# A change to a kernel

A Trainium2 kernel in raw Bass. Each change is traced through the code before it is run; then its result is given, and at the end why.

## The inputs

The reference program's inputs, by name, type and shape:

~~~text
x: float32 [3125, 16]
src: int32 [100000]
dst: int32 [100000]
edge_attr_16: float32 [100000, 16]
L0_gnn_W1_l: float32 [16, 32]
L0_gnn_b1: float32 [32]
L0_gnn_W1_r: float32 [16, 32]
L0_gnn_W2_l: float32 [32, 16]
L0_gnn_b2: float32 [16]
L0_gnn_W2_r: float32 [32, 16]
L1_gnn_W1: float32 [16, 32]
L1_gnn_b1: float32 [32]
L1_gnn_W2: float32 [32, 64]
L1_gnn_b2: float32 [64]
L1_gnn_W3: float32 [64, 128]
L1_gnn_b3: float32 [128]
L1_gnn_Wl1: float32 [128, 64]
L1_gnn_bl1: float32 [64]
L1_gnn_Wl2: float32 [64, 32]
L1_gnn_bl2: float32 [32]
L1_gnn_Wl3: float32 [32, 16]
L1_gnn_bl3: float32 [16]
L2_gnn_W1: float32 [64, 32]
L2_gnn_b1: float32 [64]
L2_gnn_W2: float32 [16, 64]
L2_gnn_b2: float32 [16]
L3_gnn_W_msg: float32 [16, 256]
L3_gnn_b_msg: float32 [256]
L3_gnn_W_attn: float32 [16, 256]
L3_gnn_b_attn: float32 [256]
~~~

## The kernel

This version passes the check below. Parts that the changes do not touch are left out, as marked.

~~~python
from contextlib import ExitStack
import numpy as np
import concourse.bass as bass
from concourse import mybir
F32 = mybir.dt.float32
BF16 = mybir.dt.bfloat16
I32 = mybir.dt.int32
ALU = mybir.AluOpType
ACT = mybir.ActivationFunctionType
AX = mybir.AxisListType
P = 128
N = 3125
E = 100000
D = 16
TILES = -(-N // P)
NP = TILES * P
# ... lines 17 to 23 left out
CHUNK = 8
HALF = CHUNK // 2
# ... lines 26 to 29 left out
SPLIT_AT = 71
SPLIT_STEPS = SPLIT_LANE // SPLIT_AT
TAIL = E - P * SPLIT_LANE
EA_ROWS = P * SPLIT_LANE + P
# ... lines 34 to 38 left out
def constants():
    c = np.zeros((P, C_END), np.float32)
    c[:, C_EYE:C_EYE + P] = np.eye(P)
    c[:, C_IOTA:C_IOTA + P] = np.arange(P)[None, :]
    c[:, C_NODE:C_NODE + TILES] = np.arange(TILES)[None, :] * P + np.arange(P)[:, None]
    part = [0] * 16 + [1] * 16 + [2] * 16 + [0] * 16 + [1] * 16 + [0] * 16 + [0, 1, 2]
    for row, which in enumerate(part):
        c[row, C_PART + which] = 1.0
    return c
class Chain:
    def __init__(self, eng, sem, base=0):
        self.eng, self.sem, self.base, self.n = eng, sem, base, 0
    def __call__(self, ins):
        ins.then_inc(self.sem, 1)
        self.n += 1
    def sync(self):
        self.eng.wait_ge(self.sem, self.base + self.n)
    def step(self, ins):
        self(ins)
        self.sync()
    def publish(self, ins, sem, value):
        ins.then_inc(sem, 1)
        self.eng.wait_ge(sem, value)
def settled(eng, reg, sem, value):
    eng.reg_mov(reg, value)
# ... lines 64 to 69 stand in the diff
    def sb(self, name, shape, dt=F32):
        return self.ctx.enter_context(self.nc.sbuf_tensor(f"{self.tag}_{name}", shape, dt))
    def ps(self, name, shape, dt=F32):
        return self.ctx.enter_context(self.nc.psum_tensor(f"{self.tag}_{name}", shape, dt))
    def sem(self, name):
        return self.ctx.enter_context(self.nc.semaphore(f"{self.tag}_{name}"))
def spread(ap, shape):
    while len(ap.shape) < len(shape):
        ap = ap.unsqueeze(len(ap.shape))
    return ap.broadcast_to(shape)
def stage_pad(nc, g, ins):
    with ExitStack() as ctx:
        s = Scope(nc, ctx, "pad")
        pad_ids = s.sb("pad_ids", [32, (EP - E) // 32], I32)
        loaded, pad_set, stored = s.sem("loaded"), s.sem("pad_set"), s.sem("stored")
        with nc.Block() as block:
            @block.gpsimd
            def _(pool):
                pool.memset(pad_ids[:], PADID).then_inc(pad_set, 1)
            @block.sync
            def _(sp):
                sp.dma_start(g.const[:], ins["constants"]).then_inc(loaded, 16)
# ... lines 92 to 114 left out
def stage_split(nc, g, ins):
    steps = SPLIT_STEPS + 1
    with ExitStack() as ctx:
        s = Scope(nc, ctx, "split")
        ea = [s.sb(f"ea{b}", [P, SPLIT_AT, D]) for b in range(2)]
# ... lines 120 to 127 left out
        main_out = g.ea6_d[0:P * SPLIT_LANE, :].rearrange("(p t) k -> p t k", p=P)
        with nc.Block() as block:
            @block.sync
            def _(sp):
                for k in range(steps):
# ... lines 133 to 135 left out
                    if k < SPLIT_STEPS:
                        sp.dma_start(ea[b][:], main[:, k * SPLIT_AT:(k + 1) * SPLIT_AT, :]).then_inc(loaded[b], 16)
                    else:
                        sp.wait_ge(tail_zeroed, 1)
                        sp.dma_start(ea[b][0:TAIL, 0, :], ins["edge_attr_16"][P * SPLIT_LANE:E, :]).then_inc(loaded[b], 16)
            @block.gpsimd
            def _(pool):
# ... lines 143 to 148 left out
                for k in range(steps):
# ... lines 150 to 153 left out
                    else:
                        pool.dma_start(g.ea6_d[P * SPLIT_LANE:EA_ROWS, :], out[b][:, 0, :]).then_inc(stored[b], 16)
# ... lines 156 to 158 left out
            def _(act):
                for k in range(steps):
# ... lines 161 to 165 left out
                    act.activation(rows[:, :, 0:3 * D].rearrange("p t (c d) -> p t c d", c=3),
                                   ea[b][:, 0:n, :].unsqueeze(2).broadcast_to([P, n, 3, D]), ACT.Copy).then_inc(part1, 1)
# ... lines 168 to 173 left out
            def _(dve):
                for k in range(steps):
# ... lines 176 to 179 left out
                    dve.tensor_tensor(rest1[b][:, 0:n, :], ea[b][:, 0:n, :], out[b][:, 0:n, 0:D],
# ... lines 181 to 185 left out
                    if k == SPLIT_STEPS - 2:
                        dve.wait_ge(left1, k + 1)
                        dve.memset(ea[SPLIT_STEPS % 2][:, 0, :], 0.0).then_inc(tail_zeroed, 1)
def stage_offsets(nc, g):
    with ExitStack() as ctx:
# ... lines 191 to 212 left out
        with nc.Block() as block:
# ... lines 214 to 236 left out
            def _(pool):
                pool.wait_ge(dve_n, SET + LASTS + 2 + TILES + 1)
                for t in range(TILES):
                    pool.indirect_dma_start(window_i[:, t, :], None, g.dst_d[:].rearrange("(b e) -> b e", e=P),
                                            bass.IndirectOffsetOnAxis(block_at[:, t:t + 1], 0)).then_inc(windows_in, 16)
# ... lines 242 to 286 left out
def stage_adjacency(nc, g):
    with ExitStack() as ctx:
        s = Scope(nc, ctx, "adj")
        at = s.sb("at", [P, TILES])
        at_i = s.sb("at_i", [P, TILES], I32)
# ... lines 292 to 304 left out
        prepared, windows_in, rows_ready, turned, copied, hot_lo_n = map(
            s.sem, ("prepared", "windows_in", "rows_ready", "turned", "copied", "hot_lo_n"))
        hot_ready = [s.sem(f"hot_ready{b}") for b in range(2)]
        column_ready = [s.sem(f"column_ready{b}") for b in range(2)]
        moved = [[s.sem(f"moved{b}{h}") for h in range(2)] for b in range(2)]
        def each_group(eng, body):
            with eng.Fori(0, TILES // 2) as q:
                with eng.Fori(0, turns) as j:
                    for b in range(2):
                        body(b, (0, 1), q * turns + j, q, j)
            q = TILES // 2
            with eng.Fori(0, turns) as j:
                for b in range(2):
                    body(b, (0,), j + q * turns, q, j)
        with nc.Block() as block:
            @block.gpsimd
            def _(pool):
                pool.wait_ge(prepared, 3)
                for t in range(TILES):
                    pool.indirect_dma_start(ids[:, t, :], None, g.src_d[:].rearrange("(e o) -> e o", o=1),
                                            bass.IndirectOffsetOnAxis(at_i[:, t:t + 1], 0)).then_inc(windows_in, 16)
# ... lines 326 to 331 stand in the diff
                c.sync()
                c.step(dve.tensor_copy(at_i[:], at[:]))
                c(dve.tensor_copy(left[:, 0:TILES], g.deg[:]))
                c(dve.memset(ids[:, TILES:2 * PAIRS, :], 0))
                c.sync()
                c.step(dve.tensor_tensor(outside[:], g.const[:, C_IOTA:C_IOTA + WIN].unsqueeze(1)
                                         .broadcast_to([P, 2 * PAIRS, WIN]),
                                         spread(left[:], [P, 2 * PAIRS, WIN]), ALU.is_ge))
                dve.wait_ge(windows_in, 16 * TILES)
                c.step(dve.tensor_scalar(ids2[:], ids[:], P - 1, None, ALU.bitwise_and))
                c.step(dve.tensor_copy(lo_rows[:], ids2[:]))
                c.step(dve.tensor_scalar(ids2[:], ids[:], P.bit_length() - 1, None, ALU.arith_shift_right))
                dve.scalar_tensor_tensor(out=hi_rows[:], in0=outside[:], scalar=100.0, in1=ids2[:],
                                         op0=ALU.mult, op1=ALU.add).then_inc(rows_ready, 1)
                for q in range(PAIRS):
                    dve.wait_ge(turned, q + 1)
                    dve.tensor_copy(lo_t[:, q * P:(q + 1) * P], ps_t[:, 0, :]).then_inc(copied, 1)
# ... lines 349 to 356 stand in the diff
                    dve.tensor_tensor(hot_hi[b][:], spread(hi_t[:, bass.ds(col, NODES)], [P, NODES, TILES]),
                                      g.iota_bf[:, 0:TILES].unsqueeze(1).broadcast_to([P, NODES, TILES]),
                                      ALU.is_equal).then_inc(hot_ready[b], 1)
                each_group(dve, hot)
            @block.tensor
            def _(pe):
                pe.wait_ge(rows_ready, 1)
                for q in range(PAIRS):
                    if q:
                        pe.wait_ge(copied, 2 * q)
                    pe.transpose(ps_t[:, 0, :], lo_rows[:, 2 * q:2 * q + 2, :].rearrange("p t w -> p (t w)"), g.eye_bf[:])
                    pe.transpose(ps_t[:, 1, :], hi_rows[:, 2 * q:2 * q + 2, :].rearrange("p t w -> p (t w)"),
                                 g.eye_bf[:]).then_inc(turned, 1)
# ... lines 370 to 376 stand in the diff
                                           hot_lo[b][h * WIN:(h + 1) * WIN, n, :],
                                           hot_hi[b][h * WIN:(h + 1) * WIN, n, :], start=True, stop=True)
                    mm.then_inc(column_ready[b], 1)
                each_group(pe, products)
# ... lines 381 to 387 stand in the diff
                                       ps[b][h][:].rearrange("p (n s) -> p s n", n=NODES), ACT.Copy).then_inc(moved[b][h], 1)
                each_group(act, move)
def norm(dve, c, g, out, x, root_asked, root_done, asked):
    shape = [P, TILES, D]
    c.step(dve.tensor_reduce(g.mean[:], x, AX.X, ALU.add))
    c.step(dve.tensor_scalar(g.mean[:], g.mean[:], 1.0 / D, None, ALU.mult))
    c.step(dve.tensor_tensor(g.centred[:], x, spread(g.mean[:], shape), ALU.subtract))
    c.step(dve.tensor_tensor(g.squares[:], g.centred[:], g.centred[:], ALU.mult))
    c.step(dve.tensor_reduce(g.mean[:], g.squares[:], AX.X, ALU.add))
    c.step(dve.tensor_scalar(g.root_in[:], g.mean[:], 1.0 / D, LN_EPS, ALU.mult, ALU.add))
    asked[0] += 1
    dve.engine_nop().then_inc(root_asked, 1)
    dve.wait_ge(root_done, asked[0])
    c.step(dve.reciprocal(g.mean[:], g.root_in[:]))
    c.step(dve.tensor_tensor(out, g.centred[:], spread(g.mean[:], shape), ALU.mult))
    c.step(dve.tensor_scalar(out, out, 0.0, None, ALU.max))
class NodeOps:
    def __init__(self, dve, act_sem, chain):
        self.dve, self.c = dve, chain
    def tt(self, out, a, b, op):
        self.c.step(self.dve.tensor_tensor(out, a, b, op))
    def ts(self, out, a, s1, s2, op0, op1=None):
        self.c.step(self.dve.tensor_scalar(out, a, s1, s2, op0, op1) if op1 is not None
# ... lines 411 to 415 left out
def stage_layers01(nc, g, ins, debug=None):
    with ExitStack() as ctx:
# ... lines 418 to 437 left out
        weights_in, dve_n, parts_ready, input_ready, turned, copied, dense_done, added = map(
            s.sem, ("weights_in", "dve_n", "parts_ready", "input_ready", "turned", "copied", "dense_done", "added"))
        agg_done = [s.sem(f"agg_done{b}") for b in range(2)]
        agg_read = [s.sem(f"agg_read{b}") for b in range(2)]
        out_done, root_asked, root_done = s.sem("out_done"), s.sem("root_asked"), s.sem("root_done")
        agg_order = {0: 0, 1: 1, 2: 2, 3: 3, 4: 4}
        even, odd = (TILES + 1) // 2, TILES // 2
        def parts_view(a):
            w = widths[a]
            return parts[:].rearrange("p t s f -> p (t s f)")[:, 0:TILES * 3 * w].rearrange("p (t k) -> p t k", t=TILES)
        def tiles_of(step):
            return range(step * DENSE_TILES, min(TILES, (step + 1) * DENSE_TILES))
        with nc.Block() as block:
            @block.sync
            def _(sp):
                n = 0
                for d, rows in enumerate(weights):
                    for name, a, b in rows:
                        sp.dma_start(W[d][a:b, :], ins[name]).then_inc(weights_in, 16)
                        n += 1
                for d, name in enumerate(names):
                    o = dims[d][1]
                    sp.dma_start(bias[d][:], ins[name].unsqueeze(0).broadcast_to([P, o])).then_inc(weights_in, 16)
                    n += 1
                sp.wait_ge(weights_in, 16 * n)
                assert n == LOADS
            @block.tensor
            def _(pe):
                pe.wait_ge(weights_in, 16 * LOADS)
                def aggregate(a):
# ... lines 468 to 474 stand in the diff
                        mm.then_inc(agg_done[b], 1)
                    with pe.Fori(0, TILES // 2) as i:
                        for b in range(2):
                            tile(b, i + a * (even if b == 0 else odd), i * 2 + b)
                    tile(0, TILES // 2 + a * even, TILES - 1)
                def dense(d):
                    k, o = dims[d]
                    source = cat if d < 5 else feat
                    for step in range(DENSE_STEPS):
                        n = d * DENSE_STEPS + step
                        b = n % 2
                        tiles = tiles_of(step)
                        if step == 0:
                            pe.wait_ge(input_ready, d + 1)
                        if n >= 2:
                            pe.wait_ge(copied, n - 1)
                        for t in tiles:
                            mm = pe.transpose(turn_ps[b][0:k, (t - tiles[0]) * P:(t - tiles[0] + 1) * P],
                                              source[:, t, 0:k], g.const[:, C_EYE:C_EYE + P])
                        mm.then_inc(turned, 1)
                        if step:
# ... lines 496 to 515 left out
            def _(act):
# ... lines 517 to 525 left out
                def copies(d):
                    k = dims[d][0]
                    for step in range(DENSE_STEPS):
                        n = d * DENSE_STEPS + step
                        b, tiles = n % 2, tiles_of(step)
                        act.wait_ge(turned, n + 1)
                        if n >= 2:
                            act.wait_ge(dense_done, n - 1)
                        act.activation(turned_sb[b][0:k, 0:len(tiles) * P], turn_ps[b][0:k, 0:len(tiles) * P],
                                       ACT.Copy).then_inc(copied, 1)
                roots(1)
                for d in range(8):
                    if d == 2:
                        roots(2)
                        roots(3)
                    if d < 5:
                        outs(d)
                    copies(d)
                roots(4)
                roots(5)
            @block.vector
            def _(dve):
# ... lines 548 to 553 stand in the diff
                    w = widths[a]
                    p3 = parts_view(a)
                    for part in range(3):
                        now = p3[:, :, part * w:(part + 1) * w]
                        cur = source if part == 0 else rest[:, :, 0:w]
                        ins_ = dve.tensor_copy(now, cur)
                        if part == 2:
                            ins_.then_inc(parts_ready, 1)
                        else:
                            c.step(ins_)
                            ops.tt(rest[:, :, 0:w], cur, now, ALU.subtract)
                    def tile(b, i, t):
                        dve.wait_ge(agg_done[b], i + 1)
                        dve.tensor_reduce(summed[:, bass.ds(t, 1), 0:w],
                                          agg_ps[b][:, 0:3 * w].rearrange("p (s f) -> p f s", f=w), AX.X,
                                          ALU.add).then_inc(agg_read[b], 1)
                    with dve.Fori(0, TILES // 2) as i:
# ... lines 571 to 578 stand in the diff
                    for step in range(DENSE_STEPS):
                        n = d * DENSE_STEPS + step
                        b, tiles = n % 2, tiles_of(step)
                        dve.wait_ge(dense_done, n + 1)
                        m = len(tiles)
                        dve.tensor_tensor(feat[:, tiles[0]:tiles[0] + m, 0:o],
                                          out_ps[b][:, 0:m * o].rearrange("p (t o) -> p t o", o=o),
                                          bias[d][:].unsqueeze(1).broadcast_to([P, m, o]), ALU.add).then_inc(added, 1)
                    dve.wait_ge(added, (d + 1) * DENSE_STEPS)
                    if relu:
                        ops.ts(feat[:, :, 0:o], feat[:, :, 0:o], 0.0, None, ALU.max)
                dve.wait_ge(weights_in, 16 * LOADS)
                norm_relu(g.h[:], g.x[:])
                ops.ts(inv_deg[:], g.deg[:], 1.0, None, ALU.max)
                c.step(dve.reciprocal(inv_deg[:], inv_deg[:]))
                aggregate(0, g.h[:])
                ops.tt(cat[:, :, 0:D], summed[:, :, 0:D], spread(inv_deg[:], [P, TILES, D]), ALU.mult)
                ops.ts(cat[:, :, D:2 * D], g.h[:], 0.0, None, ALU.add)
                dense(0, True)
                aggregate(1, feat[:, :, 0:32])
                ops.tt(cat[:, :, 0:32], summed[:, :, 0:32], spread(inv_deg[:], [P, TILES, 32]), ALU.mult)
                ops.ts(cat[:, :, 32:64], feat[:, :, 0:32], 0.0, None, ALU.add)
# ... lines 601 to 605 left out
                dve.engine_nop().then_inc(root_asked, 1)
# ... lines 607 to 626 left out
                dve.engine_nop().then_inc(root_asked, 1)
# ... lines 628 to 630 left out
def stage_sheaf(nc, g, ins):
    with ExitStack() as ctx:
# ... lines 633 to 655 left out
        zeros = s.sb("zeros", [P, TILES * D])
# ... lines 657 to 662 left out
        zeroed, turned, copied, hid_done, hid_ready, v_done = map(
            s.sem, ("zeroed", "turned", "copied", "hid_done", "hid_ready", "v_done"))
        lane_in = s.sem("lane_in")
        idx_set = [s.sem(f"idx_set{b}") for b in range(2)]
        gathered = [s.sem(f"gathered{b}") for b in range(2)]
# ... lines 668 to 675 left out
        with nc.Block() as block:
            @block.sync
            def _(sp):
                n = 0
                sp.wait_ge(zeroed, 4)
# ... lines 681 to 701 left out
                with sp.Fori(0, GROUPS // 2) as i:
                    for b in range(2):
                        sp.wait_ge(msg_ready[b], i + 1)
                        sp.dma_start(msg_lanes[:, bass.ds(i * (2 * BATCH) + b * BATCH, BATCH), :], msg[b][:, 0]).then_inc(msg_out[b], 16)
# ... lines 706 to 708 left out
            def _(pool):
                pool.memset(W1[:], 0.0).then_inc(zeroed, 1)
                pool.memset(W2[:], 0.0).then_inc(zeroed, 1)
                pool.memset(zeros[:], 0.0).then_inc(zeroed, 1)
                pool.memset(b1[:], 0.0).then_inc(zeroed, 1)
                pool.wait_ge(lane_in, 32)
                pool.wait_ge(table_out, 16)
                reg = pool.alloc_register("shf_pool_carrier")
                pool.reg_mov(reg, 0)
                with pool.Fori(0, GROUPS // 2) as i:
                    for b in range(2):
                        pool.wait_ge(gathered[b], settled(pool, reg, zeroed, i * (32 * BATCH)))
                        for e in range(2):
                            pool.tensor_copy(idx[b][e][:], lanes[:, e, bass.ds(i * (2 * BATCH) + b * BATCH, BATCH)]).then_inc(idx_set[b], 1)
                        pool.wait_ge(idx_set[b], settled(pool, reg, zeroed, i * 2 + 2))
                        pool.wait_ge(rows_read[b], settled(pool, reg, zeroed, i))
                        for t in range(BATCH):
                            for e in range(2):
                                pool.indirect_dma_start(rows[b][:, t, e].rearrange("p a d -> p (a d)"), None, g.table_d[:],
                                                        bass.IndirectOffsetOnAxis(idx[b][e][:, t:t + 1], 0)).then_inc(gathered[b], 16)
            @block.tensor
            def _(pe):
                pe.wait_ge(loaded, 16 * SHEAF_LOADS)
                pe.wait_ge(zeroed, 4)
                pe.matmul(sum_ps[:, 0:TILES * D], zeros[:, 0:P], zeros[:], start=True, stop=False, skip_group_check=True)
                with pe.Fori(0, GROUPS // 2) as i:
                    for b in range(2):
                        k = i * 2 + b
                        pe.wait_ge(gathered[b], i * (32 * BATCH) + 32 * BATCH)
# ... lines 738 to 742 left out
                        mm.then_inc(turned, 1)
# ... lines 744 to 761 left out
                pe.matmul(sum_ps[:, 0:TILES * D], zeros[:, 0:P], zeros[:], start=False, stop=True,
                          skip_group_check=True).then_inc(summed, 1)
            @block.scalar
            def _(act):
                act.wait_ge(loaded, 16 * SHEAF_LOADS)
                with act.Fori(0, GROUPS // 2) as i:
                    for b in range(2):
                        k = i * 2 + b
                        act.wait_ge(turned, k + 1)
# ... lines 771 to 777 left out
            def _(dve):
# ... lines 779 to 781 left out
                dve.engine_nop().then_inc(table_ready, 1)
# ... lines 783 to 788 left out
                before = c.n
                with dve.Fori(0, GROUPS // 2) as i:
                    for b in range(2):
                        c = Chain(dve, chain, (i * 2 + b) * SHEAF_STEPS + before)
# ... lines 793 to 796 left out
                        dve.wait_ge(gathered[b], i * (32 * BATCH) + 32 * BATCH)
# ... lines 798 to 814 left out
                        for t in range(BATCH):
                            dve.tensor_scalar(hot_lo[b][:, t, :], g.const[:, C_IOTA:C_IOTA + P], src_lo[:, bass.ds(col + t, 1)],
                                              None, ALU.is_equal)
                        c.step(dve.tensor_tensor(hot_hi[:], spread(src_hi[:, bass.ds(col, BATCH)], [P, BATCH, TILES]),
# ... lines 819 to 825 left out
                c = Chain(dve, chain, GROUPS * SHEAF_STEPS + before)
# ... lines 827 to 829 left out
def stage_sheaf_dst(nc, g):
    BUFS = 5
    with ExitStack() as ctx:
        s = Scope(nc, ctx, "shd")
        at_i = s.sb("at_i", [P, TILES], I32)
# ... lines 835 to 841 left out
        with nc.Block() as block:
            @block.gpsimd
            def _(pool):
                pool.wait_ge(at_ready, 1)
                for t in range(TILES):
# ... lines 847 to 849 left out
                    pool.indirect_dma_start(window[b][:].rearrange("p w d -> p (w d)"), None, g.to_dst_d[:],
                                            bass.IndirectOffsetOnAxis(at_i[:, t:t + 1], 0)).then_inc(window_in[b], 16)
            @block.vector
            def _(dve):
                c = Chain(dve, chain)
                dve.tensor_copy(at_i[:], g.first[:]).then_inc(at_ready, 1)
# ... lines 856 to 871 left out
                dve.engine_nop().then_inc(table_ready, 1)
            @block.scalar
            def _(act):
# ... lines 875 to 877 left out
                act.dma_start(g.h_d[:].rearrange("(t p) d -> p t d", p=P), g.h[:]).then_inc(table_out, 16)
                act.wait_ge(table_out, 16)
def stage_attention(nc, g, ins, out):
    C2 = D * D
    with ExitStack() as ctx:
        s = Scope(nc, ctx, "att")
        wf = s.sb("wf", [P, 2 * C2])
        wr = s.sb("wr", [P, 2 * C2])
        wp = [s.sb(f"wp{i}", [P, 2 * C2], BF16) for i in range(3)]
        w6 = s.sb("w6", [P, 2 * C2], BF16)
        cur = s.sb("cur", [P, 1])
        at_i = s.sb("at_i", [P, 1], I32)
        ids_next = s.sb("ids_next", [P, CHUNK], I32)
        ids = [s.sb(f"ids{h}", [P, HALF], I32) for h in range(2)]
        ea = s.sb("ea", [P, CHUNK, P], BF16)
        ea_t = [s.sb(f"ea_t{h}", [P, HALF, P], BF16) for h in range(2)]
        hs = [s.sb(f"hs{h}", [P, HALF, D]) for h in range(2)]
        e12 = [s.sb(f"e12{h}", [P, HALF, 2, C2]) for h in range(2)]
        top, top_was, shift = s.sb("top", [P, C2]), s.sb("top_was", [P, C2]), s.sb("shift", [P, C2])
        decay = s.sb("decay", [P, C2])
        sums = s.sb("sums", [P, 2, C2])
        left, over = s.sb("left", [P, 1]), s.sb("over", [P, CHUNK])
        off_max, off_exp = s.sb("off_max", [P, CHUNK]), s.sb("off_exp", [P, CHUNK])
# ... lines 901 to 906 stand in the diff
        w_in, zeroed, w_ready_s, chain0, chain_f, chain_l, own = map(
            s.sem, ("w_in", "zeroed", "w_ready", "chain0", "chain_f", "chain_l", "own"))
        ids_in, ea_in, shift_ready, decay_ready, sums_done, sum_added, stored = map(
            s.sem, ("ids_in", "ea_in", "shift_ready", "decay_ready", "sums_done", "sum_added", "stored"))
        hs_in, turned, ea_t_ready, w_done, w_used, sub_ready, exp_ready, num_ready, half_done = (
            [s.sem(f"{name}{h}") for h in range(2)] for name in
            ("hs_in", "turned", "ea_t_ready", "w_done", "w_used", "sub_ready", "exp_ready", "num_ready", "half_done"))
        def last_chunk(eng):
            return eng.value_load(g.loops[0:1, TILES + 1:TILES + 2], min_val=2 * TILES - 1, max_val=E)
        with nc.Block() as block:
            @block.sync
            def _(sp):
                sp.wait_ge(zeroed, 2)
                n = 0
                for col, w, bias in ((0, "L3_gnn_W_msg", "L3_gnn_b_msg"), (C2, "L3_gnn_W_attn", "L3_gnn_b_attn")):
                    for part in range(6):
                        sp.dma_start(wf[part * D:(part + 1) * D, col:col + C2], ins[w]).then_inc(w_in, 16)
                        n += 1
                    for part in range(3):
                        sp.dma_start(wf[6 * D + part:6 * D + part + 1, col:col + C2], ins[bias].rearrange("(a n) -> a n", a=1)).then_inc(w_in, 16)
                        n += 1
                assert n == 18
                sp.wait_ge(w_in, 16 * n)
                sp.wait_ge(chain0, END_STEPS)
                last = TILES - 1
                sp.dma_start(out[0:last * P, :].rearrange("(t p) d -> p t d", p=P), ft[:, 1:TILES, :]).then_inc(stored, 16)
                sp.dma_start(out[last * P:N, :], ft[0:N - last * P, TILES, :]).then_inc(stored, 16)
                sp.wait_ge(stored, 32)
            @block.gpsimd
            def _(pool):
                pool.memset(wf[:], 0.0).then_inc(zeroed, 1)
                pool.memset(zeros[:], 0.0).then_inc(zeroed, 1)
                k_reg = pool.alloc_register("att_pool_k")
# ... lines 940 to 1002 stand in the diff
                        pe.wait_ge(sum_added, k + 1)
                    pe.wait_ge(num_ready[h], k + 1)
                    for r in range(HALF):
                        mm = pe.matmul(sum_ps[:], g.const[:, C_EYE:C_EYE + P], e12[h][:, r].rearrange("p a c -> p (a c)"),
                                       start=h == 0 and r == 0, stop=h == 1 and r == HALF - 1)
                    mm.then_inc(half_done[h], 1)
# ... lines 1009 to 1034 stand in the diff
                    act.activation(decay[:], shift[:], ACT.Exp).then_inc(decay_ready, 1)
                    for h in range(2):
                        act.wait_ge(sub_ready[h], k + 1)
# ... lines 1038 to 1054 stand in the diff
                    now = wf if i == 0 else wr
                    c.step(dve.tensor_copy(wp[i][:], now[:]))
                    if i < 2:
                        c.step(dve.tensor_tensor(wr[:], now[:], wp[i][:], ALU.subtract))
                c.step(dve.tensor_scalar(wf[:], wp[0][:], g.const[:, C_PART:C_PART + 1], None, ALU.mult))
                c.step(dve.scalar_tensor_tensor(out=wf[:], in0=wp[1][:], scalar=g.const[:, C_PART + 1:C_PART + 2], in1=wf[:],
                                                op0=ALU.mult, op1=ALU.add))
                c.step(dve.scalar_tensor_tensor(out=w6[:], in0=wp[2][:], scalar=g.const[:, C_PART + 2:C_PART + 3], in1=wf[:],
                                                op0=ALU.mult, op1=ALU.add))
                dve.engine_nop().then_inc(w_ready_s, 1)
                c.step(dve.memset(sums[:], 0.0))
# ... lines 1066 to 1072 stand in the diff
                    c.step(dve.tensor_scalar(ratio[:], sums[:, 1, :], 1e-30, None, ALU.max))
                    c.step(dve.reciprocal(ratio[:], ratio[:]))
                    c.step(dve.tensor_tensor(ratio[:], ratio[:], sums[:, 0, :], ALU.mult))
                    c.step(dve.tensor_reduce(ft[:, slot, :], ratio[:].rearrange("p (i j) -> p j i", i=D), AX.X, ALU.add))
                def step(c, k, first, t):
                    if first:
                        c(dve.tensor_copy(left[:], g.deg[:, bass.ds(t, 1)]))
                        c(dve.memset(top_was[:], LOWEST))
                        c(dve.memset(top[:], LOWEST))
                    else:
                        c(dve.tensor_scalar(left[:], left[:], float(-CHUNK), None, ALU.add))
                        c(dve.tensor_copy(top_was[:], top[:]))
                    c.sync()
                    c.step(dve.tensor_scalar(over[:], g.const[:, C_IOTA:C_IOTA + CHUNK], left[:, 0:1], None, ALU.is_ge))
# ... lines 1087 to 1106 stand in the diff
                        dve.tensor_tensor(e2, e2, top[:].unsqueeze(1).broadcast_to([P, HALF, C2]), ALU.subtract).then_inc(sub_ready[h], 1)
                    add_sums(c, k)
# ... lines 1109 to 1117 stand in the diff
                        dve.tensor_tensor(e12[h][:, :, 0, :], e12[h][:, :, 0, :], e12[h][:, :, 1, :], ALU.mult).then_inc(num_ready[h], 1)
                k_reg, later_reg = dve.alloc_register("att_dve_k"), dve.alloc_register("att_dve_later")
                dve.reg_mov(k_reg, 0)
                dve.reg_mov(later_reg, 0)
                with dve.Fori(0, TILES) as t:
                    k = dve.snap(k_reg)
                    cf = Chain(dve, chain_f, t * FIRST_STEPS)
                    step(cf, k, True, t)
                    assert cf.n == FIRST_STEPS, cf.n
                    dve.reg_add(k_reg, k_reg, 1)
                    chunks = dve.value_load(g.loops[0:1, bass.ds(t, 1)], min_val=2, max_val=E)
                    with dve.Fori(1, chunks):
                        k = dve.snap(k_reg)
                        cl = Chain(dve, chain_l, dve.snap(later_reg) * LATER_STEPS)
                        step(cl, k, False, t)
                        assert cl.n == LATER_STEPS, cl.n
                        dve.reg_add(k_reg, k_reg, 1)
                        dve.reg_add(later_reg, later_reg, 1)
                c = Chain(dve, chain0, before)
                add_sums(c, dve.snap(k_reg))
                finish(c, slice(TILES, TILES + 1))
                c.step(dve.tensor_tensor(ft[:, 1:, :], ft[:, 1:, :], g.x[:], ALU.add))
                assert before + c.n == END_STEPS, before + c.n
# ... lines 1141 to 1145 left out
def build(nc, ins, out, debug=None, stages=99):
    g = Shared()
    debug = debug or {}
    with ExitStack() as ctx:
# ... lines 1150 to 1153 left out
        g.ea6_d = nc.dram_tensor("ea_parts", (EA_ROWS, P), BF16).ap()
        g.table_d = nc.dram_tensor("sheaf_table", (NP, 2 * D), F32).ap()
        g.to_dst_d = nc.dram_tensor("to_dst", (EP, D), F32).ap()
        g.h_d = nc.dram_tensor("h_table", (NP, D), F32).ap()
# ... lines 1158 to 1186 left out
def dump(nc, pairs):
    with nc.semaphore() as sem, nc.Block() as block:
# ... lines 1189 to 1209 left out
~~~

## The check

Each version is built for the chip and then run in the instruction-level simulator with its race detector on. The run must end, and the outputs must be finite and agree with the reference within bounds. A version can fail by a data race, a semaphore race, a deadlock, NaN or inf, wrong values, a read of memory that it has not written, or a refusal by the build. The simulator fills memory that was never written with NaN and refuses most reads of bytes that still belong to an earlier tile.

## Change 1, to the kernel above

~~~diff
--- before.py
+++ after.py
@@ -64,6 +64,9 @@
     value = eng.snap(reg)
     eng.wait_ge(sem, 1)
     return value
+def free(eng, *sems):
+    for sem in sems:
+        eng.engine_nop().then_inc(sem, 1)
 class Scope:
     def __init__(self, nc, ctx, tag):
         self.nc, self.ctx, self.tag = nc, ctx, tag
@@ -326,6 +329,7 @@
                 pool.wait_ge(windows_in, 16 * TILES)
             @block.vector
             def _(dve):
+                free(dve, *column_ready, *moved[0], *moved[1])
                 c = Chain(dve, prepared)
                 c(dve.memset(left[:], 0.0))
                 c(dve.tensor_copy(at[:], g.first[:]))
@@ -349,8 +353,7 @@
                     dve.tensor_copy(hi_t[:, q * P:(q + 1) * P], ps_t[:, 1, :]).then_inc(copied, 1)
                 dve.wait_ge(copied, 2 * PAIRS)
                 def hot(b, halves, i, q, j):
-                    dve.wait_ge(column_ready[b], i)
-                    dve.wait_ge(hot_ready[b], i)
+                    dve.wait_ge(column_ready[b], i + 1)
                     col = q * P + j * (2 * NODES) + b * NODES
                     for n in range(NODES):
                         dve.tensor_scalar(hot_lo[b][:, n, :], g.iota_bf[:], lo_t[:, bass.ds(col + n, 1)], None, ALU.is_equal)
@@ -370,7 +373,7 @@
                 def products(b, halves, i, q, j):
                     pe.wait_ge(hot_ready[b], i + 1)
                     for h in halves:
-                        pe.wait_ge(moved[b][h], i)
+                        pe.wait_ge(moved[b][h], i + 1)
                     for n in range(NODES):
                         for h in halves:
                             mm = pe.matmul(ps[b][h][:, n * TILES:(n + 1) * TILES],
@@ -381,7 +384,7 @@
             @block.scalar
             def _(act):
                 def move(b, halves, i, q, j):
-                    act.wait_ge(column_ready[b], i + 1)
+                    act.wait_ge(column_ready[b], i + 2)
                     for h in halves:
                         node = q * (2 * P) + j * (2 * NODES) + (b * NODES + h * P)
                         act.activation(g.A[:, :, bass.ds(node, NODES)],
@@ -468,7 +471,7 @@
                     w = widths[a]
                     pe.wait_ge(parts_ready, a + 1)
                     def tile(b, i, t):
-                        pe.wait_ge(agg_read[b], i)
+                        pe.wait_ge(agg_read[b], i + 1)
                         for shi in range(TILES):
                             mm = pe.matmul(agg_ps[b][:, 0:3 * w], g.A[:, shi, bass.ds(t * P, P)],
                                            parts_view(a)[:, shi, :], start=shi == 0, stop=shi == TILES - 1)
@@ -548,6 +551,7 @@
                 c = Chain(dve, dve_n)
                 ops = NodeOps(dve, None, c)
                 asked = [0]
+                free(dve, *agg_read)
                 def norm_relu(out, x):
                     norm(dve, c, g, out, x, root_asked, root_done, asked)
                 def aggregate(a, source):
@@ -571,8 +575,8 @@
                         for b in range(2):
                             tile(b, i + a * (even if b == 0 else odd), i * 2 + b)
                     tile(0, TILES // 2 + a * even, TILES - 1)
-                    dve.wait_ge(agg_read[0], (a + 1) * even)
-                    dve.wait_ge(agg_read[1], (a + 1) * odd)
+                    dve.wait_ge(agg_read[0], (a + 1) * even + 1)
+                    dve.wait_ge(agg_read[1], (a + 1) * odd + 1)
                 def dense(d, relu):
                     k, o = dims[d]
                     dve.engine_nop().then_inc(input_ready, 1)
@@ -901,6 +905,7 @@
         ratio = s.sb("ratio", [P, C2])
         ft = s.sb("ft", [P, TILES + 1, D])
         zeros = s.sb("zeros", [P, 2 * C2])
+        warm = s.sb("warm", [P, 1])
         w_ps = [s.ps(f"w_ps{r}", [P, 2 * C2]) for r in range(HALF)]
         t_ps = s.ps("t_ps", [P, HALF, P], BF16)
         sum_ps = s.ps("sum_ps", [P, 2 * C2])
@@ -940,63 +945,72 @@
                 pool.reg_mov(k_reg, 0)
                 reg = pool.alloc_register("att_pool_carrier")
                 pool.reg_mov(reg, 0)
+                free(pool, own)
                 edges = g.src_d[:].rearrange("(e o) -> e o", o=1)
+                pool.memset(at_i[:], 0).then_inc(zeroed, 1)
+                pool.wait_ge(zeroed, 3)
+                spare = bass.IndirectOffsetOnAxis(at_i[:, 0:1], 0)
+                pool.indirect_dma_start(ids_next[:], None, edges, spare).then_inc(ids_in, 16)
+                pool.indirect_dma_start(ea[:].rearrange("p c k -> p (c k)"), None, g.ea6_d[:], spare).then_inc(ea_in, 16)
+                for h in range(2):
+                    pool.indirect_dma_start(hs[h][:, 0, :], None, g.h_d[:], spare).then_inc(hs_in[h], 16)
+                for gathered in (ids_in, ea_in, *hs_in):
+                    pool.wait_ge(gathered, 16)
                 with pool.Fori(0, TILES) as t:
                     k = pool.snap(k_reg)
-                    pool.wait_ge(ids_in, settled(pool, reg, zeroed, k * 16 + t * 16))
-                    pool.wait_ge(ea_in, settled(pool, reg, zeroed, k * 16))
-                    pool.wait_ge(own, settled(pool, reg, zeroed, k * 4 + t * 2))
+                    pool.wait_ge(ids_in, settled(pool, reg, zeroed, k * 16 + (t * 16 + 16)))
+                    pool.wait_ge(ea_in, settled(pool, reg, zeroed, k * 16 + 16))
+                    pool.wait_ge(own, settled(pool, reg, zeroed, k * 4 + (t * 2 + 1)))
                     pool.tensor_copy(cur[:], g.first[:, bass.ds(t, 1)]).then_inc(own, 1)
-                    pool.wait_ge(own, settled(pool, reg, zeroed, k * 4 + (t * 2 + 1)))
+                    pool.wait_ge(own, settled(pool, reg, zeroed, k * 4 + (t * 2 + 2)))
                     pool.tensor_copy(at_i[:], cur[:]).then_inc(own, 1)
-                    pool.wait_ge(own, settled(pool, reg, zeroed, k * 4 + (t * 2 + 2)))
+                    pool.wait_ge(own, settled(pool, reg, zeroed, k * 4 + (t * 2 + 3)))
                     pool.indirect_dma_start(ids_next[:], None, edges, bass.IndirectOffsetOnAxis(at_i[:, 0:1], 0)).then_inc(ids_in, 16)
                     chunks = pool.value_load(g.loops[0:1, bass.ds(t, 1)], min_val=2, max_val=E)
                     with pool.Fori(0, chunks):
                         k = pool.snap(k_reg)
-                        base = k * 4 + (t * 2 + 2)
-                        pool.wait_ge(turned[1], settled(pool, reg, zeroed, k))
+                        base = k * 4 + (t * 2 + 3)
+                        pool.wait_ge(turned[1], settled(pool, reg, zeroed, k + 1))
                         pool.indirect_dma_start(ea[:].rearrange("p c k -> p (c k)"), None, g.ea6_d[:],
                                                 bass.IndirectOffsetOnAxis(at_i[:, 0:1], 0)).then_inc(ea_in, 16)
-                        pool.wait_ge(ids_in, settled(pool, reg, zeroed, k * 16 + (t * 16 + 16)))
+                        pool.wait_ge(ids_in, settled(pool, reg, zeroed, k * 16 + (t * 16 + 32)))
                         for h in range(2):
-                            pool.wait_ge(hs_in[h], settled(pool, reg, zeroed, k * (16 * HALF)))
+                            pool.wait_ge(hs_in[h], settled(pool, reg, zeroed, k * (16 * HALF) + 16))
                             pool.tensor_copy(ids[h][:], ids_next[:, h * HALF:(h + 1) * HALF]).then_inc(own, 1)
                             pool.wait_ge(own, settled(pool, reg, zeroed, base + (h + 1 if h == 0 else 2)))
                             if h == 1:
-                                pool.wait_ge(ea_in, settled(pool, reg, zeroed, k * 16 + 16))
+                                pool.wait_ge(ea_in, settled(pool, reg, zeroed, k * 16 + 32))
                                 pool.tensor_scalar(cur[:], cur[:], float(CHUNK), float(E), ALU.add, ALU.min).then_inc(own, 1)
                                 pool.wait_ge(own, settled(pool, reg, zeroed, base + 3))
                                 pool.tensor_copy(at_i[:], cur[:]).then_inc(own, 1)
                                 pool.wait_ge(own, settled(pool, reg, zeroed, base + 4))
                                 pool.indirect_dma_start(ids_next[:], None, edges,
                                                         bass.IndirectOffsetOnAxis(at_i[:, 0:1], 0)).then_inc(ids_in, 16)
-                            pool.wait_ge(w_used[h], settled(pool, reg, zeroed, k * HALF))
+                            pool.wait_ge(w_used[h], settled(pool, reg, zeroed, k * HALF + 1))
                             for r in range(HALF):
                                 pool.indirect_dma_start(hs[h][:, r, :], None, g.h_d[:],
                                                         bass.IndirectOffsetOnAxis(ids[h][:, r:r + 1], 0)).then_inc(hs_in[h], 16)
                         pool.reg_add(k_reg, k_reg, 1)
                 k = pool.snap(k_reg)
-                pool.wait_ge(ids_in, settled(pool, reg, zeroed, k * 16 + 16 * TILES))
+                pool.wait_ge(ids_in, k * 16 + (16 * TILES + 16))
             @block.tensor
             def _(pe):
-                def turn(k, h, waits=True):
+                def turn(k, h):
                     if h == 0:
-                        pe.wait_ge(ea_in, k * 16 + 16)
-                        if waits:
-                            pe.wait_ge(ea_t_ready[1], k)
+                        pe.wait_ge(ea_in, k * 16 + 32)
+                        pe.wait_ge(ea_t_ready[1], k + 1)
                     else:
-                        pe.wait_ge(ea_t_ready[0], k + 1)
+                        pe.wait_ge(ea_t_ready[0], k + 2)
                     for r in range(HALF):
                         mm = pe.transpose(t_ps[:, r, :], ea[:, h * HALF + r, :], g.eye_bf[:])
                     mm.then_inc(turned[h], 1)
-                def weigh(k, h, before=None):
-                    pe.wait_ge(ea_t_ready[h], k + 1)
+                def weigh(k, h, ahead=True):
+                    pe.wait_ge(ea_t_ready[h], k + 2)
                     for r in range(HALF):
                         if h == 1:
-                            pe.wait_ge(w_used[0], k * HALF + (r + 1))
-                        elif before is not None:
-                            pe.wait_ge(w_used[1], before * HALF + (r + 1))
+                            pe.wait_ge(w_used[0], k * HALF + (r + 2))
+                        else:
+                            pe.wait_ge(w_used[1], k * HALF - HALF + (r + 2) if ahead else 1)
                         pe.matmul(w_ps[r][:], ea_t[h][:, r, :], w6[:], start=True, stop=True).then_inc(w_done[h], 1)
                 def add(k, h):
                     if h == 0:
@@ -1009,26 +1023,25 @@
                 pe.wait_ge(zeroed, 2)
                 pe.matmul(sum_ps[:], zeros[:, 0:P], zeros[:], start=True, stop=True).then_inc(sums_done, 1)
                 pe.wait_ge(w_ready_s, 1)
-                turn(0, 0, waits=False)
-                weigh(0, 0)
+                turn(0, 0)
+                turn(0, 1)
+                weigh(0, 0, ahead=False)
                 last = last_chunk(pe)
                 with pe.Fori(0, last) as k:
-                    turn(k, 1)
                     weigh(k, 1)
+                    turn(k + 1, 0)
+                    turn(k + 1, 1)
+                    weigh(k + 1, 0)
                     add(k, 0)
-                    turn(k + 1, 0)
-                    weigh(k + 1, 0, before=k)
                     add(k, 1)
-                k = last
-                turn(k, 1)
-                weigh(k, 1)
-                add(k, 0)
-                add(k, 1)
+                weigh(last, 1)
+                add(last, 0)
+                add(last, 1)
             @block.scalar
             def _(act):
                 def copy(k, h):
-                    act.wait_ge(turned[h], k + 1)
-                    act.wait_ge(w_done[h], k * HALF)
+                    act.wait_ge(turned[h], k + 2)
+                    act.wait_ge(w_done[h], k * HALF + 1)
                     act.activation(ea_t[h][:], t_ps[:], ACT.Copy).then_inc(ea_t_ready[h], 1)
                 def exps(k):
                     act.wait_ge(shift_ready, k + 1)
@@ -1038,17 +1051,19 @@
                         for r in range(HALF):
                             e2 = e12[h][:, r, 1, :]
                             act.activation(e2, e2, ACT.Exp, bias=off_exp[:, h * HALF + r:h * HALF + r + 1]).then_inc(exp_ready[h], 1)
+                act.wait_ge(zeroed, 2)
+                act.activation(warm[:], zeros[:, 0:1], ACT.Exp)
                 copy(0, 0)
+                copy(0, 1)
                 last = last_chunk(act)
                 with act.Fori(0, last) as k:
-                    copy(k, 1)
+                    copy(k + 1, 0)
+                    copy(k + 1, 1)
                     exps(k)
-                    copy(k + 1, 0)
-                k = last
-                copy(k, 1)
-                exps(k)
+                exps(last)
             @block.vector
             def _(dve):
+                free(dve, *w_used, *turned, *w_done, *half_done, *ea_t_ready, decay_ready)
                 c = Chain(dve, chain0)
                 dve.wait_ge(w_in, 16 * 18)
                 for i in range(3):
@@ -1066,7 +1081,7 @@
                 before = c.n
                 def add_sums(c, k):
                     dve.wait_ge(sums_done, 1)
-                    dve.wait_ge(half_done[1], k)
+                    dve.wait_ge(half_done[1], k + 1)
                     c.publish(dve.tensor_tensor(sums[:], sums[:], sum_ps[:].rearrange("p (a c) -> p a c", a=2), ALU.add),
                               sum_added, k + 1)
                 def finish(c, slot):
@@ -1087,20 +1102,20 @@
                     c(dve.tensor_scalar(off_max[:], over[:], OFF_MAX, None, ALU.mult))
                     c.step(dve.tensor_scalar(off_exp[:], over[:], OFF_EXP, None, ALU.mult))
                     for h in range(2):
-                        dve.wait_ge(hs_in[h], k * (16 * HALF) + 16 * HALF)
-                        dve.wait_ge(half_done[h], k)
+                        dve.wait_ge(hs_in[h], k * (16 * HALF) + (16 * HALF + 16))
+                        dve.wait_ge(half_done[h], k + 1)
                         for r in range(HALF):
-                            dve.wait_ge(w_done[h], k * HALF + (r + 1))
+                            dve.wait_ge(w_done[h], k * HALF + (r + 2))
                             dve.tensor_tensor(e12[h][:, r].rearrange("p a (i j) -> p a i j", i=D),
                                               w_ps[r][:].rearrange("p (a i j) -> p a i j", a=2, i=D),
                                               hs[h][:, r, :].unsqueeze(1).unsqueeze(3).broadcast_to([P, 2, D, D]),
                                               ALU.mult).then_inc(w_used[h], 1)
-                        dve.wait_ge(w_used[h], k * HALF + HALF)
+                        dve.wait_ge(w_used[h], k * HALF + (HALF + 1))
                         for r in range(HALF):
                             n = h * HALF + r
                             c.step(dve.scalar_tensor_tensor(out=top[:], in0=e12[h][:, r, 1, :], scalar=off_max[:, n:n + 1],
                                                             in1=top[:], op0=ALU.add, op1=ALU.max))
-                    dve.wait_ge(decay_ready, k)
+                    dve.wait_ge(decay_ready, k + 1)
                     dve.tensor_tensor(shift[:], top_was[:], top[:], ALU.subtract).then_inc(shift_ready, 1)
                     for h in range(2):
                         e2 = e12[h][:, :, 1, :]
@@ -1109,9 +1124,9 @@
                     if first:
                         finish(c, bass.ds(t, 1))
                         c.step(dve.memset(sums[:], 0.0))
-                        dve.wait_ge(decay_ready, k + 1)
+                        dve.wait_ge(decay_ready, k + 2)
                     else:
-                        dve.wait_ge(decay_ready, k + 1)
+                        dve.wait_ge(decay_ready, k + 2)
                         c.step(dve.tensor_tensor(sums[:], sums[:], decay[:].unsqueeze(1).broadcast_to([P, 2, C2]), ALU.mult))
                     for h in range(2):
                         dve.wait_ge(exp_ready[h], k * HALF + HALF)
~~~

### Trace

1. Hunks in diff order.
- `free` is added: one `engine_nop().then_inc(sem, 1)` per semaphore.
- Adjacency: `free(dve, *column_ready, *moved[0], *moved[1])`. The `hot` wait becomes `column_ready[b] >= i + 1`, and its `hot_ready[b] >= i` wait is removed. The `products` wait on `moved` becomes `i + 1`, and the `move` wait on `column_ready` becomes `i + 2`.
- Layers: `free(dve, *agg_read)`; the PE `tile` wait and the two final DVE waits go up by 1.
- Attention: `warm` [P,1] is added, plus an Exp from `zeros` on ACT.
- Pool: a nop on `own`, a memset of `at_i` (third `zeroed`), and four spare gathers into `ids_next`, `ea` and `hs[h][:, 0, :]`. Thresholds move and the last wait drops `settled`.
- PE and ACT: `turn`, `weigh` and `copy` are reordered one chunk ahead. DVE frees eleven semaphores and shifts its thresholds.

2. Adjacency counts. `column_ready[b]` holds 1 after the nop and 1+n after n `products`. At i=0 `hot` needs 1, which is the nop. At i=1 it needs 2, so product 0 has finished; at general i, product i-1. `move` needs i+2, so product i. `moved[b][h]` needs i+1, so move i-1. In the tail group `halves` is `(0,)`; h=1 is neither waited nor incremented there, so its count stays consistent.

Can a PE or ACT increment stand in for a nop? PE's first increment follows `pe.wait_ge(hot_ready[b], 1)`, and that DVE instruction stands behind the nops in a queue the Trainium skill calls strict FIFO. ACT's first `moved` increment follows PE's `column_ready`. No substitution exists.

3. Removed wait `dve.wait_ge(hot_ready[b], i)`: does the rewrite of `hot_lo[b]` and `hot_hi[b]` lose an order? `column_ready[b] >= i+1` needs product i-1, and that product waited `hot_ready[b] >= i`. The order old write, PE read, new write is kept through PE.

4. Layers. `agg_read[b]` is 1 after the nop. PE at i=0 needs 1. At i=1 it needs 2, the first `tensor_reduce`. After aggregate a, b=0 has (a+1)*13 reads plus 1, matching `(a + 1) * even + 1`; b=1 has (a+1)*12+1. Both incrementers are DVE, in order. Closed.

5. Pool's start. `zeroed` reaches 3 through memsets on one engine. SP, PE and ACT wait for 2, which is `wf` then `zeros`; the third increment comes behind those in the same queue. `pool.wait_ge(zeroed, 3)` precedes the gathers that read `at_i`, so the index is a written 0.

Sources: `src_d` elements 0 to 7, `ea6_d` rows 0 to 7 (CHUNK*P elements), `h_d` row 0. All lie inside their tensors, and earlier stages produce them: `stage_split` stores `ea6_d` and `act.dma_start(g.h_d...)` stores `h_d`. Shapes equal those of the existing gathers. Pool then waits 16 on each of the four semaphores, so `at_i`, `ids_next`, `ea` and `hs` may be rewritten afterwards.

6. Pool's counts.
- `own`: 1 + 2 per tile + 4 per chunk. At tile t before its copies it is 4k+2t+1; after `cur`, +2; after `at_i`, +3, which is the new `base`. Inside the chunk, base+1 to base+4 follow the four operations.
- `ids_in`: 16 spare + 16 per tile + 16 per chunk. Tile entry needs 16k+16t+16; inside a chunk it needs 16k+16t+32; the end is 16K+16*25+16. All match.
- `ea_in`: entry 16k+16; after this chunk's gather 16k+32. PE waits for the same value.
- `hs_in[h]`: 64k+16 before, 64k+80 after. DVE waits `64k + (64+16)`. Each threshold is the full total, so the skill's warning about partial increments of several DMAs on one semaphore does not bite.

The last wait uses `k * 16 + ...` without `settled`. PE and DVE pass such expressions to `wait_ge` directly, and the value comes from `pool.snap(k_reg)`.

7. DVE nops against other incrementers. Order: `w_used`, `turned`, `w_done`, `half_done`, `ea_t_ready`, `decay_ready`.
- PE's first `turned[0]` follows `ea_t_ready[1] >= 1`, so the `turned` nops came before. `ea_t_ready[1]` itself cannot come from `copy(0, 1)` yet, since that needs `turned[1] >= 2`.
- `copy(0, h)` waits `w_done[h] >= 1`; `weigh(0, h)` needs that copy, so only the nop can serve.
- Pool's `turned[1] >= 1` at k=0: `turn(0, 1)` needs `ea_in` 32, which Pool issues only after this wait.
- `w_used` multiplies, `half_done` additions and ACT's `decay_ready` all come later through DVE itself. Closed.

8. PE and ACT, first trips. `turn(0,0)` needs `ea_in` 32 and `ea_t_ready[1]` 1. `copy(0,0)` needs `turned[0]` 2. `turn(0,1)` needs `ea_t_ready[0]` 2, so `t_ps` has been read. `copy(0,1)` follows. `weigh(0,0)` needs `ea_t_ready[0]` 2 and `w_used[1]` 1.

In the loop at k=0, `weigh(0,1)` needs `w_used[0]` 2 to 5, the four multiplies of half 0. `turn(1,0)` needs `ea_in` 48 and `ea_t_ready[1]` 2, so `copy(0,1)` has read `t_ps`. `copy(1,0)` needs `turned[0]` 3 and `w_done[0]` 5, so `weigh(0,0)` is done with `ea_t[0]`. `turn(1,1)` needs `ea_t_ready[0]` 3. `copy(1,1)` needs `w_done[1]` 5. `weigh(1,0)` needs `w_used[1]` 4-4+2 = 2 up to 5, one per bank r, so `w_ps[r]` has been read.

9. Does running ahead form a cycle? At general k, `turn(k+1,0)` needs Pool's `ea` gather of chunk k+1, which needs `turn(k,1)` (already issued) and Pool past chunk k. Pool in chunk k waits for `w_used` of chunk k-1 only. DVE's multiplies of k-1 need `weigh(k-1,1)`, earlier on PE.

`weigh(k,1)` needs DVE's half 0 of chunk k, which needs `half_done[0]` k+1, from `add(k-1,0)`, earlier on PE. It also needs step k-1 finished, which needs `exps(k-1)`; ACT reaches that after `copy(k,0)` and `copy(k,1)`, both fed by turns earlier on PE.

`weigh(k+1,0)` waits for half 1 of chunk k, fed by `weigh(k,1)`. `add(k,0)` needs `num_ready`, hence `exps(k)`, which follows copies fed by `turn(k+1, *)`, now before the add. No cycle.

10. Last trip: the loop ends at k = last-1 having turned `last` on both halves and weighed (last,0). The tail is `weigh(last,1)`, two adds, and `exps(last)` on ACT. Chunk counts agree. The final `add_sums` needs `half_done[1]` K+1, which is K adds plus the nop.

11. Buffers under the new order. `ea` is rewritten by chunk k+1 after `turned[1]` k+2, so both turns of k are read. The `add` group in `sum_ps` starts after `sum_added` k+1; its bank is separate from `t_ps` and `w_ps`, and no weigh or turn falls between the two adds. `decay` is rewritten after `shift_ready` of the next chunk, behind DVE's use of it. `off_exp` is rewritten only after DVE waited `exp_ready` for the previous chunk.

DVE waits: `w_done` 4k+r+2, `w_used` 4k+5, `decay_ready` k+1 then k+2. All match one nop.

12. `warm`: ACT waits `zeroed` 2, reads the written `zeros`, writes exp(0)=1. Nobody reads it, and it is 4 bytes per partition. `pool.engine_nop` is new on that engine; the Trainium skill says of Vector that an `ENGINE_NOP` reaches the engine and does not settle the Pool form. The Python expression `k * HALF - HALF + (r + 2) if ahead else 1` parses as the whole sum or 1.

13. Weighing. No count, buffer or cycle failed. The riskiest new access is `turn(k + 1, 0)` writing `t_ps` and reading `ea` ahead of chunk k's adds; it is closed by `pe.wait_ge(ea_t_ready[1], k + 1)` and `pe.wait_ge(ea_in, k * 16 + 32)`. What remains is the builder's handling of the Pool nop and the direct register wait. The forecast is a pass.

Verdict before the run: it passes the check (chance of passing: 80 in 100).

### Result

The version passed the check.

## Why change 1 passed

A near version failed with a data race:

~~~text
RaceCondition: Single-core race (core 0)
WRITE(att_at_i) without proper synchronization with prior op READ(att_at_i) that updates att_hs_in0 to 16, but this WRITE only waited on att_hs_in0 >= 0.
Prior Instruction I-5772 :  PL DMACopy out=[dt.float32@att_hs0_set:[[64, 128], [1, 16]]] in=[dt.float32@h_table_set:[[16, 3200], [1, 16]], dt.int32@att_at_i_set:[[1, 128], [1, 1]], R[Pool_last_index_5770]] queue=qPoolDynamic mode=Copy oob_is_err=True cce_op=AluOpType.bypass single_packet=False ant_dge_precooked=False  update:S[att_hs_in0]+=16
[cut]
~~~

From that version to this one:

~~~diff
--- before.py
+++ after.py
@@ -955,4 +955,6 @@
                 for h in range(2):
                     pool.indirect_dma_start(hs[h][:, 0, :], None, g.h_d[:], spare).then_inc(hs_in[h], 16)
+                for gathered in (ids_in, ea_in, *hs_in):
+                    pool.wait_ge(gathered, 16)
                 with pool.Fori(0, TILES) as t:
                     k = pool.snap(k_reg)
~~~

The easiest place to break is Pool's new opening. Four spare gathers use `spare`, so each reads `at_i` as its index operand, and the first tile trip overwrites that buffer with `pool.tensor_copy(at_i[:], cur[:])`. The loop `for gathered in (ids_in, ea_in, *hs_in):` with `pool.wait_ge(gathered, 16)` makes all four finish first.

The near version lacks only those two lines. Its tile entry still waits for `ids_in` and `ea_in` at 16, which covers two of the gathers. The waits on `hs_in[h]` at 16 stand inside the chunk loop, after the `at_i` copy. The message names that gap: I-5772 gathers from `h_table` into `hs0`, reads `att_at_i` and brings `att_hs_in0` to 16, while the write waited only for `att_hs_in0 >= 0`. The writing instruction is cut off; it is likely that first `tensor_copy`. `hs_in[1]` has the same gap by the code, though the message names only `hs0`.

The deciding rule comes from the message and agrees with the Trainium skill on DMA: a transfer is finished only at its full completion increment, so an engine's write to the index buffer it reads must be ordered after that.

The other edits are consistent: each threshold rises by exactly one nop, or by 16 for a spare gather.

The trace in hindsight. The forecast was right. Step 5 decided it: it noted that Pool waits 16 on each of the four semaphores before `at_i` may be rewritten, which is the order missing from the near version. Step 13 ranked `turn(k + 1, 0)` as riskier, but its closing waits hold as well. At least two points rested on unseen matter: the store that fills `src_d` is left out (step 5), and the bank placement of `sum_ps` and `t_ps` is up to the allocator (step 11). The result settles, for build and simulator, the doubts about the Pool nop and the wait without `settled`; on a chip they are not run.

To carry over. When dummy transfers are added to pre-load semaphore counts, check that every one of them is awaited before its index buffer is first rewritten; a wait on the same semaphore that comes later in the loop is too late.
